# A change to a kernel

A Trainium2 kernel in raw Bass. Each change is traced through the code before it is run; then its result is given, and at the end why.

## The inputs

From the reference program:

~~~python
kernel_name = 'mk_adaln_d1_jaxref_r8_9634cd'
_drawn_inputs = setup_inputs
def setup_inputs(seed: int=0):
    np.random.seed(seed)
    _w = jnp.asarray
    def _L0_attn_setup():
        import jax, jax.numpy as jnp
        import numpy as np
        HIDDEN = 256
        NUM_HEADS = 16
        HEAD_DIM = 128
        WINDOW_SIZE = 64
        NUM_GLOBAL = 16
        SCALING = HEAD_DIM ** (-0.5)
        def _sliding_mask(q_len: int, kv_len: int) -> jnp.ndarray:
            q_pos = jnp.arange(q_len)[:, None]
            kv_pos = jnp.arange(kv_len)[None, :]
            half_window = WINDOW_SIZE // 2
            local = jnp.abs(q_pos - kv_pos) < half_window
            glob = (q_pos < NUM_GLOBAL) | (kv_pos < NUM_GLOBAL)
            mask = local | glob
            return jnp.where(mask, 0.0, -jnp.inf).astype(jnp.float32)
        key = jax.random.key(seed)
        ks = jax.random.split(key, 5)
        std = HIDDEN ** (-0.5)
        hidden_states = jax.random.normal(ks[0], (1, 512, HIDDEN), dtype=jnp.float32)
        Wq = jax.random.normal(ks[1], (HIDDEN, NUM_HEADS * HEAD_DIM), dtype=jnp.float32) * std
        Wk = jax.random.normal(ks[2], (HIDDEN, NUM_HEADS * HEAD_DIM), dtype=jnp.float32) * std
        Wv = jax.random.normal(ks[3], (HIDDEN, NUM_HEADS * HEAD_DIM), dtype=jnp.float32) * std
        Wo = jax.random.normal(ks[4], (NUM_HEADS * HEAD_DIM, HIDDEN), dtype=jnp.float32) * std
        return {'hidden_states': hidden_states, 'Wq': Wq, 'Wk': Wk, 'Wv': Wv, 'Wo': Wo}
    _L0_attn_in = _L0_attn_setup()
    def _L0_ffn_setup():
        import jax, jax.numpy as jnp
        import numpy as np
        DIM_IN = 256
        DIM_HIDDEN = 1024
        key = jax.random.key(seed)
        k_x, k_g, k_u, k_d = jax.random.split(key, 4)
        s_in = 1.0 / np.sqrt(DIM_IN)
        s_hid = 1.0 / np.sqrt(DIM_HIDDEN)
        x = jax.random.normal(k_x, (4, 256, DIM_IN), dtype=jnp.float32)
        w_gate = jax.random.uniform(k_g, (DIM_HIDDEN, DIM_IN), jnp.float32, -s_in, s_in)
        w_up = jax.random.uniform(k_u, (DIM_HIDDEN, DIM_IN), jnp.float32, -s_in, s_in)
        w_down = jax.random.uniform(k_d, (DIM_IN, DIM_HIDDEN), jnp.float32, -s_hid, s_hid)
        return {'x': x, 'w_gate': w_gate, 'w_up': w_up, 'w_down': w_down}
    _L0_ffn_in = _L0_ffn_setup()
    _L0_c = _w((lambda *s: np.random.randn(*s).astype(np.float32) * 0.05)(4, 256))
    _L0_wmod = _w((lambda *s: np.random.randn(*s).astype(np.float32) * 0.05)(256, 6 * 256) * 256 ** (-0.5))
    _d = {'L0_attn_hidden_states': _L0_attn_in['hidden_states'], 'L0_attn_Wq': _L0_attn_in['Wq'], 'L0_attn_Wk': _L0_attn_in['Wk'], 'L0_attn_Wv': _L0_attn_in['Wv'], 'L0_attn_Wo': _L0_attn_in['Wo'], 'L0_ffn_w_gate': _L0_ffn_in['w_gate'], 'L0_ffn_w_up': _L0_ffn_in['w_up'], 'L0_ffn_w_down': _L0_ffn_in['w_down'], 'L0_c': _L0_c, 'L0_wmod': _L0_wmod}
    _x0 = _d['L0_attn_hidden_states']
    _d['L0_attn_hidden_states'] = jax.random.normal(jax.random.fold_in(jax.random.key(seed), 1), (4, 256, 256), dtype=_x0.dtype)
    del _x0
    return _d
def setup_inputs(seed=0):
    import zlib
    import numpy as np
    out = dict(_drawn_inputs(seed))
    spreads = {}
    factors = {}
    for name, (base, spread) in spreads.items():
        noise = np.random.default_rng([zlib.crc32(name.encode()), seed]).standard_normal(out[name].shape)
        drawn = base * np.exp(spread * noise) if base else spread * noise
        out[name] = jnp.asarray(drawn.astype(out[name].dtype))
    for name, factor in factors.items():
        out[name] = (out[name] * factor).astype(out[name].dtype)
    return out
~~~

## The kernel

This version passes the check below. Parts that the changes do not touch are left out, as marked.

~~~python
import concourse.bass as bass
from concourse import mybir
from contextlib import ExitStack
F32 = mybir.dt.float32
F32R = mybir.dt.float32r
I32 = mybir.dt.int32
ALU = mybir.AluOpType
ACT = mybir.ActivationFunctionType
B, S, D = 4, 256, 256
H, DH = 16, 128
F = 1024
P = 128
KT = D // P
NT = B * S // P
HALF = B * S // 2
GLOBAL = 16
WINDOW = 32
SCALE = DH ** -0.5
EPS = 1e-5
MASKED = -1e30
GATE_MIN = 0.25
ROOT_GUESS = float(0x5F3759DF)
REACH = P + GLOBAL + WINDOW
FAR = REACH - P
PAIRS = H // 2
UNITS = 2 * B
CHUNKS = 6
NM = F // P
GROUPS = NM // 2
SLOTS = 12
FFN_W = 3 * KT * F
FFN_STEP = FFN_W // PAIRS
FFN_PARTS = 3
def chunks_of(i, first_pair, last_pair):
    if last_pair:
        return ([i] if i < CHUNKS else []), 0
    return ([0], [1, 2], [3], [4, 5])[i % 4], (0 if first_pair and i < 4 else 1)
def token_order():
    return list(range(GLOBAL, GLOBAL + P)) + list(range(GLOBAL)) + list(range(GLOBAL + P, S))
PAIR_W = 2 * 2 * KT * DH + KT * 2 * DH + 2 * D
def adaln_block_kernel(nc, x, wattn, wffn, cT, wmod, mask, identity, out):
    ctx = ExitStack()
    with ctx:
        def sb(name, shape, dt=F32):
            return ctx.enter_context(nc.sbuf_tensor(name, shape, dt))
        def sem(name):
            return ctx.enter_context(nc.semaphore(name))
        x_sb = sb("x_sb", [P, NT, D])
        cT_sb = sb("cT_sb", [P, KT, B])
        wmod_sb = sb("wmod_sb", [P, KT, 6 * D])
        mask_sb = sb("mask_sb", [P, REACH + S])
        ident = sb("ident", [P, P])
        silu_c = sb("silu_c", [P, 3, KT * B])
        mod_rows = sb("mod_rows", [B, 6 * D])
        modT = sb("modT", [P, 4, KT, B])
        gates_bc = sb("gates_bc", [P, B, 2, D])
        stats = sb("stats", [P, NT, 6])
        mv = sb("mv", [P, NT, 2])
        root = sb("root", [P, 5, NT])
        haff = sb("haff", [P, 2, KT, S])
        hT = [sb(f"hT_{n}", [P, KT, B * S], F32R) for n in ("hi", "lo")]
        wqk_raw = sb("wqk_raw", [P, 2, 2 * KT * DH])
        wv_raw = sb("wv_raw", [P, KT, 2 * DH])
        wo_raw = sb("wo_raw", [P, 2, D])
        wqk = [sb(f"wqk_{n}", [P, 2, 2, KT, DH], F32R) for n in ("hi", "lo")]
# ... lines 66 to 77 left out
        turn = sb("turn", [P, 1])
        acc = sb("acc", [P, NT, D])
        tanh_g = wmod_sb[:, 0, 0:2 * HALF].rearrange("p (r n) -> p r n", r=2)
        gated = wmod_sb[:, 1, 0:2 * HALF].rearrange("p (r n) -> p r n", r=2)
        def z_rows(layer, t):
            if layer == 0:
                return acc[:, t, :]
            return wmod_sb[:, t // 2 % 2, 2 * HALF + t % 2 * D:2 * HALF + (t % 2 + 1) * D]
        def gated_slot(part, g):
            g = g % SLOTS
            if g < 8:
                return qkT[part][:, g // 4, g // 2 % 2, g % 2, :]
            return v[part][:, 2 * (g - 8):2 * (g - 8) + 2, :].rearrange("p a b -> p (a b)")
        bank = [ctx.enter_context(nc.psum_tensor(f"bank{i}", [P, 512], F32)) for i in range(8)]
# ... lines 92 to 97 left out
        gates_dram = nc.dram_tensor("gates_scratch", [B, 2 * D], F32).ap()
        x_in = [sem(f"x_in{i}") for i in range(2)]
        ident_in, mask_in, c_in = sem("ident_in"), sem("mask_in"), sem("c_in")
# ... lines 101 to 104 left out
        mod_psum = sem("mod_psum")
        mod_copied = sem("mod_copied")
        modT_psum, modT_ready = sem("modT_psum"), sem("modT_ready")
        gates_row, gates_out, gates_in = sem("gates_row"), sem("gates_out"), sem("gates_in")
        chain_v = sem("chain_v")
        chain_g = sem("chain_g")
# ... lines 111 to 113 left out
        zT_ready = sem("zT_ready")
        haff_ready = sem("haff_ready")
        hT_hi, hT_ready = sem("hT_hi"), sem("hT_ready")
# ... lines 117 to 130 left out
        def f(ap):
            return ap.bitcast(F32)
        def halves(pe, psum, a, b, first, last):
            (a_hi, a_lo), (b_hi, b_lo) = a, b
            pe.matmul(psum, a_hi, b_hi, start=first, stop=False)
            pe.matmul(psum, a_hi, b_lo, start=False, stop=False)
            return pe.matmul(psum, a_lo, b_hi, start=False, stop=last)
        @block.sync
        def _(sp):
            def load_x(half):
                tiles = slice(4 * half, 4 * half + 4)
                sp.dma_start(x_sb[:, tiles, :], x[:, tiles, :]).then_inc(x_in[half], 16)
            def load(pair, raw, start, width, arrived):
                sp.dma_start(raw, wattn[:, bass.ds(pair * PAIR_W + start, width)]).then_inc(arrived, 16)
            def load_qk(pair):
                load(pair, wqk_raw[:, :, :].rearrange("p a n -> p (a n)"), 0, 4 * KT * DH, wqk_in)
            def load_v(pair):
                load(pair, wv_raw[:, :, :].rearrange("p a n -> p (a n)"), 4 * KT * DH, 2 * KT * DH, wv_in)
            def load_o(pair):
                load(pair, wo_raw[:, :, :].rearrange("p a n -> p (a n)"), 6 * KT * DH, 2 * D, wo_in)
            def load_ffn(pair):
                sp.dma_start(wffn_raw[:, :], wffn[:, bass.ds(pair * FFN_STEP, FFN_STEP)]).then_inc(wffn_in, 16)
            load_x(0)
            load_qk(0)
            load_x(1)
            load_v(0)
            load_o(0)
            load_ffn(0)
            with sp.Fori(1, PAIRS) as pair:
                sp.wait_ge(wqk_split, 2 * pair)
                load_qk(pair)
                sp.wait_ge(wv_split, pair)
                load_v(pair)
                sp.wait_ge(wo_split, pair)
                load_o(pair)
                sp.wait_ge(wffn_split, FFN_PARTS * pair)
                load_ffn(pair)
            for t in range(NT):
                sp.wait_ge(y_ready, t + 1)
                sp.dma_start(out[:, t, :], acc[:, t, :]).then_inc(y_out, 16)
            sp.wait_ge(y_out, NT * 16)
        @block.gpsimd
        def _(pool):
            per_pair = 4 + FFN_PARTS
            def split_step(raw, hi, lo, done, count):
                pool.tensor_scalar(hi, raw, 1.0, 1.0, ALU.mult, ALU.mult).then_inc(chain_p, 1)
                pool.wait_ge(chain_p, count)
                pool.tensor_tensor(lo, raw, f(hi), ALU.subtract).then_inc(done, 1)
            def split_qk(pair, head, count):
                split_step(wqk_raw[:, head, :],
                           wqk[0][:, head, :, :, :].rearrange("p a k n -> p (a k n)"),
                           wqk[1][:, head, :, :, :].rearrange("p a k n -> p (a k n)"), wqk_split, count)
            def split_v(pair, count):
                split_step(wv_raw[:, :, :], wv_s[0][:, :, :], wv_s[1][:, :, :], wv_split, count)
            def split_o(pair, count):
                split_step(wo_raw[:, :, :], wo_s[0][:, :, :], wo_s[1][:, :, :], wo_split, count)
            def split_ffn(pair, part, count):
                w = FFN_STEP // FFN_PARTS
                raw = wffn_raw[:, part * w:(part + 1) * w]
                hi = wffn_s[0][:, bass.ds(pair * FFN_STEP + part * w, w)]
                lo = wffn_s[1][:, bass.ds(pair * FFN_STEP + part * w, w)]
                pool.tensor_copy(hi, raw).then_inc(chain_p, 1)
                pool.wait_ge(chain_p, count)
                pool.tensor_tensor(lo, raw, f(hi), ALU.subtract).then_inc(wffn_split, 1)
            def normalise(n, i):
                pool.wait_ge(rinv_ready, n + 1)
                r = i % 2
                pool.tensor_tensor(prob[:, r, 0, 0:REACH], prob[:, r, 0, 0:REACH],
                                   rinv[:, r, 0:1].broadcast_to([P, REACH]), ALU.mult)
                pool.tensor_scalar(prob[:, r, 1, :], prob[:, r, 1, :], rinv[:, r, 1:2], 1.0,
                                   ALU.mult, ALU.mult).then_inc(softmax_ready, 1)
            pool.memset(prob[:, :, 0, REACH:S], 0.0)
            for part in range(2):
                last = pool.memset(f(pT[part][:, 1, REACH:S]), 0.0)
            last.then_inc(zeros, 1)
            pool.wait_ge(wqk_in, 16)
            split_qk(0, 0, 1)
            split_qk(0, 1, 2)
            pool.wait_ge(wv_in, 16)
            split_v(0, 3)
            pool.wait_ge(zT_ready, B)
            pool.memset(acc[:, :, :], 0.0).then_inc(acc_zero, 1)
            def after_attention(b):
                pool.wait_ge(gates_in, 16)
                pool.wait_ge(outp_added, B * (PAIRS - 1) + b + 1)
                tiles = slice(2 * b, 2 * b + 2)
                g = gates_bc[:, b:b + 1, 0, :].broadcast_to([P, 2, D])
                pool.tensor_tensor(acc[:, tiles, :], acc[:, tiles, :], g, ALU.mult).then_inc(chain_g, 1)
                grown[0] += 1
                pool.wait_ge(chain_g, grown[0])
                pool.tensor_tensor(x_sb[:, tiles, :], x_sb[:, tiles, :], acc[:, tiles, :], ALU.add)\
                    .then_inc(x2_ready, 1)
            grown = [0]
            def pair_of_heads(pair, last_pair):
                base = pair * per_pair + 3
                first_chunk = 12 * pair
                done = 0
                ffn_steps = (1, 2, 6) if last_pair else (1, 6, 7)
                for i in range(UNITS):
                    if i == 1:
                        pool.wait_ge(wffn_in, 16 * (pair + 1))
                    if i == 2 and not last_pair:
                        pool.wait_ge(wqk_in, 16 * (pair + 2))
                        pool.wait_ge(chunk_ready, first_chunk + CHUNKS + 2)
                    if i == 3:
                        pool.wait_ge(wo_in, 16 * (pair + 1))
                        if not (isinstance(pair, int) and pair == 0):
                            pool.wait_ge(outp_ready, B * pair)
                    if i == 4 and not last_pair:
                        pool.wait_ge(chunk_ready, first_chunk + CHUNKS + 4)
                    if i == 5 and not last_pair:
                        pool.wait_ge(wv_in, 16 * (pair + 2))
                        pool.wait_ge(chunk_ready, first_chunk + 2 * CHUNKS)
                    normalise(UNITS * pair + i, i)
                    done += 1
                    if i == 2 and not last_pair:
                        split_qk(pair + 1, 0, base + done)
                    elif i == 3:
                        split_o(pair, base + done)
                    elif i == 4 and not last_pair:
                        split_qk(pair + 1, 1, base + done)
                    elif i == 5 and not last_pair:
                        split_v(pair + 1, base + done)
                    elif i in ffn_steps:
                        split_ffn(pair, ffn_steps.index(i), base + done)
                    else:
                        done -= 1
                    if last_pair and i == 4:
                        after_attention(0)
            pair_of_heads(0, False)
            with pool.Fori(1, PAIRS - 1) as pair:
                pair_of_heads(pair, False)
            pair_of_heads(PAIRS - 1, True)
            after_attention(1)
            after_attention(2)
            for g in range(B * GROUPS):
                pool.wait_ge(gated_hi, g + 1)
                pool.tensor_tensor(gated_slot(1, g), gated[:, g % 2, :], f(gated_slot(0, g)), ALU.subtract)\
                    .then_inc(gated_lo, 1)
                if g == 1:
                    after_attention(3)
        @block.tensor
        def _(pe):
            sc = silu_c[:, 2, :].rearrange("p (k b) -> p k b", b=B)
            def modulation_T(ps):
                pe.wait_ge(wmod_in[0], 16)
                for q in range(2):
                    for m in range(KT):
                        at = (q * KT + m) * B
                        for k in range(KT):
                            last = pe.matmul(ps[:, at:at + B], wmod_sb[:, k, q * D + m * P:q * D + (m + 1) * P],
                                             sc[:, k, :], start=(k == 0), stop=(k == KT - 1))
                last.then_inc(modT_psum, 1)
            def modulation(third, ps):
                pe.wait_ge(wmod_in[1], 16)
                for k in range(KT):
                    last = pe.matmul(ps[0:B, :], sc[:, k, :], wmod_sb[:, k, third * 2 * D:(third + 1) * 2 * D],
                                     start=(k == 0), stop=(k == KT - 1))
                last.then_inc(mod_psum, 1)
            def transpose_modulation(ps):
                for q in range(2):
                    for m in range(KT):
                        col = (3 + q) * D + m * P
                        at = (q * KT + m) * B
                        last = pe.transpose(ps[:, at:at + B], mod_rows[:, col:col + P], ident[0:B, 0:B])
                last.then_inc(modT_psum, 1)
            def transpose_rows(layer, b):
                pe.wait_ge(z_ready, B * layer + b + 1)
                for k in range(KT):
                    for t in range(2):
                        last = pe.transpose(zT_bank[layer][b][:, k * S + t * P:k * S + (t + 1) * P],
                                            z_rows(layer, 2 * b + t)[:, k * P:(k + 1) * P], ident[:, :])
                last.then_inc(zT_ready, 1)
            pe.wait_ge(silu_ready, 1)
            modulation_T(bank[7])
# ... lines 306 to 328 left out
            def weights_for(pair, i):
                def wait():
                    if i == 0 or i == 2:
                        pe.wait_ge(wqk_split, 2 * pair + (1 if i == 0 else 2))
                    if i == 4:
                        pe.wait_ge(wv_split, pair + 1)
                return wait
            def scores(n, c0, i):
                half, head, b = i // 4, i % 2, i // 2 % 2
                pe.wait_ge(chunk_lo, c0 + (2 if head == 0 else 4))
                if not (isinstance(n, int) and n < 2):
                    pe.wait_ge(masked, 2 * (n - 1))
                cols = slice(b * S, (b + 1) * S)
                for t in range(2):
                    last = halves(pe, score_bank[i % 2][:, t * S:(t + 1) * S],
                                  [q[:, half, head, 0, b * S + t * P:b * S + (t + 1) * P] for q in qkT],
                                  [q[:, half, head, 1, cols] for q in qkT], True, True)
                last.then_inc(scores_ready, 1)
            def transpose_probs(n, i):
                pe.wait_ge(softmax_ready, n + 1)
                if not (isinstance(n, int) and n < 1):
                    pe.wait_ge(pT_lo, n)
                pr = prob[:, i % 2, :, :]
                pe.transpose(pT_bank[:, 0:P], pr[:, 0, P:S], ident[:, :])
                pe.transpose(pT_bank[:, P:S], pr[:, 1, P:S], ident[:, :])
                pe.transpose(pT_bank[:, S:S + P], pr[:, 0, 0:P], ident[:, :])
                pe.transpose(pT_bank[:, S + P:S + REACH], pr[0:FAR, 1, 0:P], ident[0:FAR, 0:FAR])\
                  .then_inc(pT_ready, 1)
            def attend(n, c0, i):
                half, head, b = i // 4, i % 2, i // 2 % 2
                pe.wait_ge(chunk_lo, c0 + CHUNKS)
                pe.wait_ge(pT_lo, n + 1)
                if not (isinstance(n, int) and n < 1):
                    pe.wait_ge(oT_lo, n)
                t0 = 4 * half + 2 * b
                for slot, t in ((0, 1), (1, 0)):
                    last = halves(pe, oT_bank[:, 0:S],
                                  [w[:, t0 + t, head * DH:(head + 1) * DH] for w in v],
                                  [p[:, slot, :] for p in pT], slot == 0, slot == 1)
                last.then_inc(oT_ready, 1)
            def project_out(u, n_done, pair, i):
# ... lines 370 to 380 left out
                last.then_inc(outp_ready, 1)
            pe.wait_ge(hT_ready, 2)
            for i in range(CHUNKS):
                chunk(i, weights_for(0, i), 0, i)
                if i == 4:
                    pe.wait_ge(mod_copied, 1)
                if i in (3, 4):
                    transpose_rows(0, i - 1)
            pe.wait_ge(zeros, 1)
            def pair_of_heads(pair, first_pair, last_pair):
                for i in range(UNITS):
                    n = UNITS * pair + i
                    seg = i // 4
                    c0 = 2 * CHUNKS * pair + CHUNKS * seg
                    c_seg = 0 if last_pair else seg
                    c_base, c_pair, c_half = 2 * CHUNKS * pair + CHUNKS * (c_seg + 1), pair + c_seg, 1 - c_seg
                    chunks, early = chunks_of(i, first_pair, last_pair)
                    scores(n, c0, i)
                    if first_pair and i == 0:
                        pe.wait_ge(modT_ready, 1)
                        modulation(2, bank[7])
                        pe.wait_ge(hT_ready, B)
                    if not (first_pair and i < 2):
                        attend(n - 2, c0 if i % 4 > 1 else c0 - CHUNKS, (i - 2) % UNITS)
                    for c in chunks[:early]:
                        chunk(c_base + c, weights_for(c_pair, c), c_half, c)
                    if not (first_pair and i == 0):
                        transpose_probs(n - 1, i - 1)
                    if first_pair and i == 2:
                        pe.wait_ge(mod_copied, 2)
                        transpose_modulation(bank[7])
                    for c in chunks[early:]:
                        chunk(c_base + c, weights_for(c_pair, c), c_half, c)
                    if i % 2 == 0 and not (first_pair and i < 4):
                        project_out(B * pair + (i - 4) // 2, n - 2, pair if i >= 4 else pair - 1, i)
                    if last_pair and i == 7:
                        transpose_rows(1, 0)
# ... lines 418 to 426 left out
            def gate_up(b, j):
                g = GROUPS * b + j
                pe.wait_ge(hT_ready, B + b + 1)
                if g == 0:
                    pe.wait_ge(wffn_split, FFN_PARTS * PAIRS)
                    pe.wait_ge(chunk_lo, 2 * CHUNKS * PAIRS)
                if g == 1:
                    pe.wait_ge(masked, 2 * UNITS * PAIRS)
                if g >= 2:
                    pe.wait_ge(gated_done, g - 1)
                for kind in range(2):
                    for m in range(2):
                        for k in range(KT):
                            col = (kind * KT + k) * F + (2 * j + m) * P
                            last = halves(pe, gu_banks[g % 2][kind][:, m * S:(m + 1) * S],
                                          [w[:, col:col + P] for w in wffn_s],
                                          [t[:, k, b * S:(b + 1) * S] for t in hT], k == 0, k == KT - 1)
                    last.then_inc(gu_ready, 1)
            def down(b, tiles):
                for t in tiles:
                    ps_bank, at = down_bank[2 * b + t]
                    for m in range(NM):
                        g = GROUPS * b + m // 2
                        pe.wait_ge(gated_lo, g + 1)
                        col = 2 * KT * F + m * D
                        tok = slice(m % 2 * S + t * P, m % 2 * S + (t + 1) * P)
                        last = halves(pe, ps_bank[:, at:at + D], [gated_slot(p, g)[:, tok] for p in (0, 1)],
                                      [w[:, col:col + D] for w in wffn_s], m == 0, m == NM - 1)
                last.then_inc(down_ready, 1)
# ... lines 456 to 465 left out
                        pe.wait_ge(haff_ready, B + b + 1)
                        transpose_rows(1, b + 1)
            pe.wait_ge(outp_added, B * PAIRS)
            down(B - 2, (0, 1))
            for t in range(2):
                pe.wait_ge(y_ready, 2 * t + 2)
                down(B - 1, (t,))
        @block.scalar
        def _(act):
            act.dma_start(cT_sb[:, :, :], cT).then_inc(c_in, 16)
            cols = (slice(0, 2 * D), slice(2 * D, 6 * D))
            act.dma_start(wmod_sb[:, :, cols[0]], wmod[:, :, cols[0]]).then_inc(wmod_in[0], 16)
            act.dma_start(ident[:, :], identity).then_inc(ident_in, 16)
            act.wait_ge(c_in, 16)
            act.activation(silu_c[:, 0, :], cT_sb[:, :, :].rearrange("p k b -> p (k b)"), ACT.Exp, scale=-1.0)\
               .then_inc(exp_c, 1)
            act.dma_start(wmod_sb[:, :, cols[1]], wmod[:, :, cols[1]]).then_inc(wmod_in[1], 16)
            act.dma_start(mask_sb[:, :], mask).then_inc(mask_in, 16)
            def modulate(layer, b):
                if layer == 0 and b == 0:
                    act.wait_ge(modT_ready, 1)
                act.wait_ge(zT_ready, B * layer + b + 1)
                if B * layer + b >= 2:
                    act.wait_ge(hT_ready, B * layer + b - 1)
                for k in range(KT):
                    last = act.activation(haff[:, b % 2, k, :], zT_bank[layer][b][:, k * S:(k + 1) * S],
                                          ACT.Identity, scale=modT[:, 2 * layer + 1, k, b:b + 1],
                                          bias=modT[:, 2 * layer, k, b:b + 1])
                last.then_inc(haff_ready, 1)
                act.wait_ge(haff_ready, B * layer + b + 1)
                act.activation(hT[0][:, :, b * S:(b + 1) * S], haff[:, b % 2, :, :], ACT.Copy).then_inc(hT_hi, 1)
            modulate(0, 0)
            modulate(0, 1)
            def chunk_copy(c, half, i):
                act.wait_ge(chunk_ready, c + 1)
                ps = proj_bank[i % 3]
                if i < 4:
                    dst = qkT[0][:, half, i // 2, i % 2, :]
                else:
                    t = 4 * half + 2 * (i - 4)
                    dst = v[0][:, t:t + 2, :].rearrange("p a b -> p (a b)")
                act.activation(dst, ps[:, :], ACT.Copy).then_inc(chunk_hi, 1)
            def exps(n, i):
                for t, width in ((0, REACH), (1, S)):
                    act.wait_ge(masked, 2 * n + t + 1)
                    p = prob[:, i % 2, t, 0:width]
                    act.activation(p, p, ACT.Exp, bias=nmax[:, i % 2, t:t + 1], scale=-1.0,
                                   accum_out=rsum[:, i % 2, t:t + 1]).then_inc(exp_done, 1)
            def pT_copy(n):
                act.wait_ge(pT_ready, n + 1)
                act.activation(pT[0][:, :, :].rearrange("p a b -> p (a b)")[:, 0:S + REACH],
                               pT_bank[:, 0:S + REACH], ACT.Copy).then_inc(pT_hi, 1)
            for i in range(CHUNKS):
                chunk_copy(i, 0, i)
                if i in (3, 4):
                    modulate(0, i - 1)
            act.wait_ge(zeros, 1)
            def oT_unit(pair, j):
                n = UNITS * pair + j
                act.wait_ge(oT_ready, n + 1)
                if not (isinstance(pair, int) and UNITS * pair + j < 4):
                    act.wait_ge(outp_ready, B * pair + j // 2 - 1)
                act.activation(oT[0][:, j % 4, :], oT_bank[:, 0:S], ACT.Copy).then_inc(oT_hi, 1)
            def pair_of_heads(pair, first_pair, last_pair):
                for i in range(UNITS):
                    n = UNITS * pair + i
                    c_seg = 0 if last_pair else i // 4
                    c_base, c_half = 2 * CHUNKS * pair + CHUNKS * (c_seg + 1), 1 - c_seg
                    chunks, early = chunks_of(i, first_pair, last_pair)
                    exps(n, i)
                    if not (first_pair and i < 2):
                        oT_unit(pair, i - 2)
                    for c in chunks[:early]:
                        chunk_copy(c_base + c, c_half, c)
                    if not (first_pair and i == 0):
                        pT_copy(n - 1)
                    for c in chunks[early:]:
                        chunk_copy(c_base + c, c_half, c)
                    if first_pair and i == 4:
                        act.wait_ge(gates_row, 2)
                        g_rows = mod_rows[:, :].rearrange("b (a c d) -> b a c d", a=2, c=3)[:, :, 2, :]
                        act.dma_start(gates_dram.rearrange("b (g d) -> b g d", g=2), g_rows).then_inc(gates_out, 16)
                    if first_pair and i == 6:
                        act.wait_ge(gates_out, 16)
                        act.dma_start(gates_bc[:, :, :, :].rearrange("p b g d -> p (b g d)"),
                                      gates_dram.rearrange("b n -> (b n)").partition_broadcast(P))\
                           .then_inc(gates_in, 16)
            pair_of_heads(0, True, False)
            with act.Fori(1, PAIRS - 1) as pair:
                pair_of_heads(pair, False, False)
            pair_of_heads(PAIRS - 1, False, True)
            modulate(1, 0)
            oT_unit(PAIRS, -2)
            pT_copy(UNITS * PAIRS - 1)
            for g in range(B * GROUPS):
# ... lines 561 to 570 left out
                if g >= SLOTS:
                    act.wait_ge(down_ready, 1)
                act.activation(gated_slot(0, g), gated[:, g % 2, :], ACT.Copy).then_inc(gated_hi, 1)
        @block.vector
        def _(dve):
            chained = [0]
            def link(ins):
                chained[0] += 1
                ins.then_inc(chain_v, 1)
                dve.wait_ge(chain_v, chained[0])
            def ln_stats(t0, n):
                for t in range(t0, t0 + n):
                    last = dve.bn_stats(stats[:, t, :], x_sb[:, t, :])
                link(last)
                for t in range(t0, t0 + n):
                    last = dve.bn_aggr(mv[:, t, :], stats[:, t, :])
                link(last)
                dve.tensor_scalar(root[:, 4, t0:t0 + n], mv[:, t0:t0 + n, 0], -1.0, None, ALU.mult)
                link(dve.tensor_scalar(root[:, 0, t0:t0 + n], mv[:, t0:t0 + n, 1], EPS, None, ALU.add))
            def root_rows(t0, n):
                return [root[:, r, t0:t0 + n] for r in range(4)]
            def root_guess(t0, n):
                var, y, a, _ = root_rows(t0, n)
                link(dve.tensor_scalar(a.bitcast(I32), var.bitcast(I32), 1, None, ALU.logical_shift_right))
                link(dve.tensor_scalar(y.bitcast(I32), a.bitcast(I32), -1.0, ROOT_GUESS, ALU.mult, ALU.add))
            def root_step(t0, n):
                var, y, a, b = root_rows(t0, n)
                link(dve.tensor_tensor(a, y, y, ALU.mult))
                link(dve.scalar_tensor_tensor(b, a, -0.5, var, ALU.mult, ALU.mult))
                link(dve.scalar_tensor_tensor(y, b, 1.5, y, ALU.add, ALU.mult))
            def ln_root(t0, n):
                root_guess(t0, n)
                for _ in range(3):
                    root_step(t0, n)
            def ln_rows(layer, t0, n):
                for t in range(t0, t0 + n):
                    last = dve.tensor_scalar(z_rows(layer, t), x_sb[:, t, :], root[:, 4, t:t + 1],
                                             root[:, 1, t:t + 1], ALU.add, ALU.mult)
                    if t % 2 == 1:
                        last.then_inc(z_ready, 1)
            def h_lo(layer, b):
                dve.wait_ge(hT_hi, B * layer + b + 1)
                dve.tensor_tensor(hT[1][:, :, b * S:(b + 1) * S], haff[:, b % 2, :, :],
                                  f(hT[0][:, :, b * S:(b + 1) * S]), ALU.subtract).then_inc(hT_ready, 1)
            def copy_modulation(third, ps):
                dve.wait_ge(mod_psum, third)
                dve.tensor_copy(mod_rows[:, third * 2 * D:(third + 1) * 2 * D], ps[0:B, :]).then_inc(mod_copied, 1)
            def copy_modT(j, ps):
                dve.wait_ge(modT_psum, j + 1)
                src = ps[:, 0:2 * KT * B].rearrange("p (q k b) -> p q k b", q=2, k=KT)
                dve.tensor_copy(modT[:, 2 * j, :, :], src[:, 0, :, :])
                dve.tensor_scalar(modT[:, 2 * j + 1, :, :], src[:, 1, :, :], 1.0, None, ALU.add)\
                   .then_inc(modT_ready, 1)
            def clamp_gate(which):
                g = mod_rows[:, (3 * which + 2) * D:(3 * which + 3) * D]
                sign, size = haff[0:B, 0, which, :], haff[0:B, 1, which, :]
                dve.tensor_scalar(sign, g, 0.0, 2.0, ALU.is_ge, ALU.mult)
                link(dve.tensor_scalar(size, g, -1.0, GATE_MIN, ALU.mult, ALU.max))
                link(dve.tensor_tensor(size, g, size, ALU.max))
                dve.scalar_tensor_tensor(g, sign, -1.0, size, ALU.add, ALU.mult).then_inc(gates_row, 1)
            dve.wait_ge(exp_c, 1)
            link(dve.tensor_scalar(silu_c[:, 1, :], silu_c[:, 0, :], 1.0, None, ALU.add))
            link(dve.reciprocal(silu_c[:, 0, :], silu_c[:, 1, :]))
            dve.tensor_tensor(silu_c[:, 2, :], silu_c[:, 0, :], cT_sb[:, :, :].rearrange("p k b -> p (k b)"),
                              ALU.mult).then_inc(silu_ready, 1)
            dve.wait_ge(x_in[0], 16)
            ln_stats(0, 4)
            ln_root(0, 4)
            ln_rows(0, 0, 4)
            copy_modT(0, bank[7])
            h_lo(0, 0)
            h_lo(0, 1)
            def chunk_rest(c, half, i):
                dve.wait_ge(chunk_hi, c + 1)
                ps = proj_bank[i % 3]
                if i < 4:
                    hi, lo = (t[:, half, i // 2, i % 2, :] for t in qkT)
                else:
                    t0 = 4 * half + 2 * (i - 4)
                    hi, lo = (t[:, t0:t0 + 2, :].rearrange("p a b -> p (a b)") for t in v)
                dve.tensor_tensor(lo, ps[:, :], f(hi), ALU.subtract).then_inc(chunk_lo, 1)
            def oT_rest(pair, j):
                n = UNITS * pair + j
                dve.wait_ge(oT_hi, n + 1)
                dve.tensor_tensor(oT[1][:, j % 4, :], oT_bank[:, 0:S], f(oT[0][:, j % 4, :]), ALU.subtract)\
                   .then_inc(oT_lo, 1)
            def mask_scores(n, i):
                for t, width in ((0, REACH), (1, S)):
                    dve.tensor_tensor_reduce(out=prob[:, i % 2, t, 0:width],
                                             in0=score_bank[i % 2][:, t * S:t * S + width],
                                             in1=mask_sb[:, t * REACH:t * REACH + width],
                                             scale=-SCALE, scalar=3e38, op0=ALU.add, op1=ALU.min,
                                             accum_out=nmax[:, i % 2, t:t + 1]).then_inc(masked, 1)
            def invert_sums(n, i):
                dve.wait_ge(exp_done, 2 * n + 2)
                dve.reciprocal(rinv[:, i % 2, :], rsum[:, i % 2, :]).then_inc(rinv_ready, 1)
            def pT_rest(n):
                dve.wait_ge(pT_hi, n + 1)
                hi, lo = (t[:, :, :].rearrange("p a b -> p (a b)")[:, 0:S + REACH] for t in pT)
                dve.tensor_tensor(lo, pT_bank[:, 0:S + REACH], f(hi), ALU.subtract).then_inc(pT_lo, 1)
            def add_output(u, b):
                dve.wait_ge(outp_ready, u + 1)
                a = acc[:, 2 * b:2 * b + 2, :]
                dve.tensor_tensor(a, out_bank[:, :].rearrange("p (t d) -> p t d", t=2), a, ALU.add)\
                   .then_inc(outp_added, 1)
            dve.wait_ge(x_in[1], 16)
            ln_stats(4, 4)
            copy_modulation(1, bank[6])
            chunk_rest(0, 0, 0)
            ln_root(4, 4)
            chunk_rest(1, 0, 1)
            ln_rows(0, 4, 4)
            chunk_rest(2, 0, 2)
            chunk_rest(3, 0, 3)
            h_lo(0, 2)
            chunk_rest(4, 0, 4)
            h_lo(0, 3)
            chunk_rest(5, 0, 5)
            dve.wait_ge(zeros, 1)
            dve.wait_ge(mask_in, 16)
            def pair_of_heads(pair, first_pair, last_pair):
                for i in range(UNITS):
                    n = UNITS * pair + i
                    c_seg = 0 if last_pair else i // 4
                    c_base, c_half = 2 * CHUNKS * pair + CHUNKS * (c_seg + 1), 1 - c_seg
                    chunks, early = chunks_of(i, first_pair, last_pair)
                    if not (first_pair and i < 2):
                        dve.wait_ge(pT_ready, n - 1)
                    dve.wait_ge(scores_ready, n + 1)
                    dve.memset(turn[:, :], 0.0)
                    mask_scores(n, i)
                    if last_pair and i == 6:
                        root_guess(0, 2)
                        root_step(0, 2)
                    if last_pair and i == 7:
                        ln_rows(1, 0, 2)
                    invert_sums(n, i)
                    if last_pair and i == 6:
                        root_step(0, 2)
                    if not (first_pair and i < 2):
                        oT_rest(pair, i - 2)
                    if first_pair and i == 0:
                        copy_modulation(2, bank[7])
                    for c in chunks[:early]:
                        chunk_rest(c_base + c, c_half, c)
                    if not (first_pair and i == 0):
                        pT_rest(n - 1)
                    for c in chunks[early:]:
                        chunk_rest(c_base + c, c_half, c)
                    if first_pair and i == 2:
                        copy_modT(1, bank[7])
                        clamp_gate(0)
                    if first_pair and i == 3:
                        clamp_gate(1)
                        dve.wait_ge(acc_zero, 1)
                    if i % 2 == 0 and not (first_pair and i < 4):
                        add_output(B * pair + (i - 4) // 2, (i - 4) // 2 % B)
                    if last_pair and i == 5:
                        dve.wait_ge(x2_ready, 1)
                        ln_stats(0, 2)
                    if last_pair and i == 6:
                        root_step(0, 2)
            pair_of_heads(0, True, False)
            with dve.Fori(1, PAIRS - 1) as pair:
                pair_of_heads(pair, False, False)
            pair_of_heads(PAIRS - 1, False, True)
            oT_rest(PAIRS, -2)
            h_lo(1, 0)
            pT_rest(UNITS * PAIRS - 1)
            add_output(B * PAIRS - 2, 2)
            def finish(t, n):
                ps_bank, at = down_bank[t]
                ps = ps_bank[:, at:at + n * D].rearrange("p (t d) -> p t d", t=n)
                tiles = slice(t, t + n)
                g = gates_bc[:, t // 2:t // 2 + 1, 1, :].broadcast_to([P, n, D])
                link(dve.tensor_tensor(acc[:, tiles, :], ps, g, ALU.mult))
                dve.tensor_tensor(acc[:, tiles, :], acc[:, tiles, :], x_sb[:, tiles, :], ALU.add)\
                   .then_inc(y_ready, n)
            for g in range(B * GROUPS):
                b, j = g // GROUPS, g % GROUPS
                dve.wait_ge(tanh_done, g + 1)
                t = tanh_g[:, g % 2, :]
                link(dve.scalar_tensor_tensor(t, t, 1.0, gu_banks[g % 2][0][:, :], ALU.add, ALU.mult))
                dve.wait_ge(gu_ready, 2 * g + 2)
                if g >= 2:
                    dve.wait_ge(gated_lo, g - 1)
                dve.scalar_tensor_tensor(gated[:, g % 2, :], t, 0.5, gu_banks[g % 2][1][:, :],
                                         ALU.mult, ALU.mult).then_inc(gated_done, 1)
                if g == 0:
                    oT_rest(PAIRS, -1)
# ... lines 761 to 766 left out
                if g == GROUPS + 1:
                    dve.wait_ge(x2_ready, B)
                    ln_stats(4, 4)
                    ln_root(4, 4)
                    dve.wait_ge(zT_ready, B + 2)
                    ln_rows(1, 4, 4)
                if j == 2 and b < B - 1:
# ... lines 774 to 782 left out
_OUTS = [((P, NT, D), "float32")]
def kernel(**inputs):
# ... lines 785 to 789 left out
    def by_partition(w):
        return w.reshape(-1, P, w.shape[1]).transpose(1, 0, 2)
# ... lines 792 to 808 left out
    for name, value in named:
        value = _np.ascontiguousarray(value)
        arrays[f"in_{name}"] = value
        args.append(nc.dram_tensor(f"in_{name}", value.shape, _mybir.dt.from_np(value.dtype),
                                   kind="ExternalInput").ap())
    for i, (shape, dtype) in enumerate(_OUTS):
        args.append(nc.dram_tensor(f"out_{i}", shape, _mybir.dt.from_np(_np.dtype(dtype)),
# ... lines 816 to 822 left out
~~~

## The check

Each version is built for the chip and then run in the instruction-level simulator with its race detector on. The run must end, and the outputs must be finite and agree with the reference within bounds. A version can fail by a data race, a semaphore race, a deadlock, NaN or inf, wrong values, a read of memory that it has not written, or a refusal by the build. The simulator fills memory that was never written with NaN and refuses most reads of bytes that still belong to an earlier tile.

## Change 1, to the kernel above

~~~diff
--- before.py
+++ after.py
@@ -53,6 +53,7 @@
         silu_c = sb("silu_c", [P, 3, KT * B])
         mod_rows = sb("mod_rows", [B, 6 * D])
         modT = sb("modT", [P, 4, KT, B])
+        gate_tmp = sb("gate_tmp", [B, 2, D])
         gates_bc = sb("gates_bc", [P, B, 2, D])
         stats = sb("stats", [P, NT, 6])
         mv = sb("mv", [P, NT, 2])
@@ -150,6 +151,7 @@
                 load(pair, wo_raw[:, :, :].rearrange("p a n -> p (a n)"), 6 * KT * DH, 2 * D, wo_in)
             def load_ffn(pair):
                 sp.dma_start(wffn_raw[:, :], wffn[:, bass.ds(pair * FFN_STEP, FFN_STEP)]).then_inc(wffn_in, 16)
+            sp.dma_start(cT_sb[:, :, :], cT).then_inc(c_in, 16)
             load_x(0)
             load_qk(0)
             load_x(1)
@@ -199,6 +201,24 @@
                                    rinv[:, r, 0:1].broadcast_to([P, REACH]), ALU.mult)
                 pool.tensor_scalar(prob[:, r, 1, :], prob[:, r, 1, :], rinv[:, r, 1:2], 1.0,
                                    ALU.mult, ALU.mult).then_inc(softmax_ready, 1)
+            chained = [0]
+            def link(ins):
+                chained[0] += 1
+                ins.then_inc(chain_g, 1)
+                pool.wait_ge(chain_g, chained[0])
+            def clamp_gate(which):
+                pool.wait_ge(mod_copied, which + 1)
+                g = mod_rows[:, (3 * which + 2) * D:(3 * which + 3) * D]
+                sign, size = gate_tmp[:, 0, :], gate_tmp[:, 1, :]
+                pool.tensor_scalar(size, g, -1.0, GATE_MIN, ALU.mult, ALU.max)
+                link(pool.tensor_scalar(sign, g, 0.0, 2.0, ALU.is_ge, ALU.mult))
+                link(pool.tensor_tensor(size, g, size, ALU.max))
+                link(pool.tensor_scalar(sign, sign, -1.0, 1.0, ALU.add, ALU.mult))
+                pool.tensor_tensor(g, sign, size, ALU.mult).then_inc(gates_row, 1)
+            def h_lo(b):
+                pool.wait_ge(hT_hi, b + 1)
+                pool.tensor_tensor(hT[1][:, :, b * S:(b + 1) * S], haff[:, b % 2, :, :],
+                                   f(hT[0][:, :, b * S:(b + 1) * S]), ALU.subtract).then_inc(hT_ready, 1)
             pool.memset(prob[:, :, 0, REACH:S], 0.0)
             for part in range(2):
                 last = pool.memset(f(pT[part][:, 1, REACH:S]), 0.0)
@@ -208,20 +228,20 @@
             split_qk(0, 1, 2)
             pool.wait_ge(wv_in, 16)
             split_v(0, 3)
-            pool.wait_ge(zT_ready, B)
+            clamp_gate(0)
+            pool.wait_ge(hT_ready, 2)
+            h_lo(2)
+            h_lo(3)
             pool.memset(acc[:, :, :], 0.0).then_inc(acc_zero, 1)
             def after_attention(b):
                 pool.wait_ge(gates_in, 16)
                 pool.wait_ge(outp_added, B * (PAIRS - 1) + b + 1)
                 tiles = slice(2 * b, 2 * b + 2)
                 g = gates_bc[:, b:b + 1, 0, :].broadcast_to([P, 2, D])
-                pool.tensor_tensor(acc[:, tiles, :], acc[:, tiles, :], g, ALU.mult).then_inc(chain_g, 1)
-                grown[0] += 1
-                pool.wait_ge(chain_g, grown[0])
+                link(pool.tensor_tensor(acc[:, tiles, :], acc[:, tiles, :], g, ALU.mult))
                 pool.tensor_tensor(x_sb[:, tiles, :], x_sb[:, tiles, :], acc[:, tiles, :], ALU.add)\
                     .then_inc(x2_ready, 1)
-            grown = [0]
-            def pair_of_heads(pair, last_pair):
+            def pair_of_heads(pair, first_pair, last_pair):
                 base = pair * per_pair + 3
                 first_chunk = 12 * pair
                 done = 0
@@ -234,7 +254,7 @@
                         pool.wait_ge(chunk_ready, first_chunk + CHUNKS + 2)
                     if i == 3:
                         pool.wait_ge(wo_in, 16 * (pair + 1))
-                        if not (isinstance(pair, int) and pair == 0):
+                        if not first_pair:
                             pool.wait_ge(outp_ready, B * pair)
                     if i == 4 and not last_pair:
                         pool.wait_ge(chunk_ready, first_chunk + CHUNKS + 4)
@@ -255,12 +275,14 @@
                         split_ffn(pair, ffn_steps.index(i), base + done)
                     else:
                         done -= 1
+                    if first_pair and i == 0:
+                        clamp_gate(1)
                     if last_pair and i == 4:
                         after_attention(0)
-            pair_of_heads(0, False)
+            pair_of_heads(0, True, False)
             with pool.Fori(1, PAIRS - 1) as pair:
-                pair_of_heads(pair, False)
-            pair_of_heads(PAIRS - 1, True)
+                pair_of_heads(pair, False, False)
+            pair_of_heads(PAIRS - 1, False, True)
             after_attention(1)
             after_attention(2)
             for g in range(B * GROUPS):
@@ -472,7 +494,6 @@
                 down(B - 1, (t,))
         @block.scalar
         def _(act):
-            act.dma_start(cT_sb[:, :, :], cT).then_inc(c_in, 16)
             cols = (slice(0, 2 * D), slice(2 * D, 6 * D))
             act.dma_start(wmod_sb[:, :, cols[0]], wmod[:, :, cols[0]]).then_inc(wmod_in[0], 16)
             act.dma_start(ident[:, :], identity).then_inc(ident_in, 16)
@@ -494,8 +515,13 @@
                 last.then_inc(haff_ready, 1)
                 act.wait_ge(haff_ready, B * layer + b + 1)
                 act.activation(hT[0][:, :, b * S:(b + 1) * S], haff[:, b % 2, :, :], ACT.Copy).then_inc(hT_hi, 1)
+            def copy_modulation(third, ps):
+                act.wait_ge(mod_psum, third)
+                act.activation(mod_rows[:, third * 2 * D:(third + 1) * 2 * D], ps[0:B, :], ACT.Copy)\
+                   .then_inc(mod_copied, 1)
             modulate(0, 0)
             modulate(0, 1)
+            copy_modulation(1, bank[6])
             def chunk_copy(c, half, i):
                 act.wait_ge(chunk_ready, c + 1)
                 ps = proj_bank[i % 3]
@@ -533,6 +559,8 @@
                     c_base, c_half = 2 * CHUNKS * pair + CHUNKS * (c_seg + 1), 1 - c_seg
                     chunks, early = chunks_of(i, first_pair, last_pair)
                     exps(n, i)
+                    if first_pair and i == 0:
+                        copy_modulation(2, bank[7])
                     if not (first_pair and i < 2):
                         oT_unit(pair, i - 2)
                     for c in chunks[:early]:
@@ -612,22 +640,12 @@
                 dve.wait_ge(hT_hi, B * layer + b + 1)
                 dve.tensor_tensor(hT[1][:, :, b * S:(b + 1) * S], haff[:, b % 2, :, :],
                                   f(hT[0][:, :, b * S:(b + 1) * S]), ALU.subtract).then_inc(hT_ready, 1)
-            def copy_modulation(third, ps):
-                dve.wait_ge(mod_psum, third)
-                dve.tensor_copy(mod_rows[:, third * 2 * D:(third + 1) * 2 * D], ps[0:B, :]).then_inc(mod_copied, 1)
             def copy_modT(j, ps):
                 dve.wait_ge(modT_psum, j + 1)
                 src = ps[:, 0:2 * KT * B].rearrange("p (q k b) -> p q k b", q=2, k=KT)
                 dve.tensor_copy(modT[:, 2 * j, :, :], src[:, 0, :, :])
                 dve.tensor_scalar(modT[:, 2 * j + 1, :, :], src[:, 1, :, :], 1.0, None, ALU.add)\
                    .then_inc(modT_ready, 1)
-            def clamp_gate(which):
-                g = mod_rows[:, (3 * which + 2) * D:(3 * which + 3) * D]
-                sign, size = haff[0:B, 0, which, :], haff[0:B, 1, which, :]
-                dve.tensor_scalar(sign, g, 0.0, 2.0, ALU.is_ge, ALU.mult)
-                link(dve.tensor_scalar(size, g, -1.0, GATE_MIN, ALU.mult, ALU.max))
-                link(dve.tensor_tensor(size, g, size, ALU.max))
-                dve.scalar_tensor_tensor(g, sign, -1.0, size, ALU.add, ALU.mult).then_inc(gates_row, 1)
             dve.wait_ge(exp_c, 1)
             link(dve.tensor_scalar(silu_c[:, 1, :], silu_c[:, 0, :], 1.0, None, ALU.add))
             link(dve.reciprocal(silu_c[:, 0, :], silu_c[:, 1, :]))
@@ -675,17 +693,13 @@
                    .then_inc(outp_added, 1)
             dve.wait_ge(x_in[1], 16)
             ln_stats(4, 4)
-            copy_modulation(1, bank[6])
             chunk_rest(0, 0, 0)
             ln_root(4, 4)
+            ln_rows(0, 4, 2)
             chunk_rest(1, 0, 1)
-            ln_rows(0, 4, 4)
-            chunk_rest(2, 0, 2)
-            chunk_rest(3, 0, 3)
-            h_lo(0, 2)
-            chunk_rest(4, 0, 4)
-            h_lo(0, 3)
-            chunk_rest(5, 0, 5)
+            ln_rows(0, 6, 2)
+            for i in range(2, CHUNKS):
+                chunk_rest(i, 0, i)
             dve.wait_ge(zeros, 1)
             dve.wait_ge(mask_in, 16)
             def pair_of_heads(pair, first_pair, last_pair):
@@ -709,8 +723,6 @@
                         root_step(0, 2)
                     if not (first_pair and i < 2):
                         oT_rest(pair, i - 2)
-                    if first_pair and i == 0:
-                        copy_modulation(2, bank[7])
                     for c in chunks[:early]:
                         chunk_rest(c_base + c, c_half, c)
                     if not (first_pair and i == 0):
@@ -719,9 +731,7 @@
                         chunk_rest(c_base + c, c_half, c)
                     if first_pair and i == 2:
                         copy_modT(1, bank[7])
-                        clamp_gate(0)
                     if first_pair and i == 3:
-                        clamp_gate(1)
                         dve.wait_ge(acc_zero, 1)
                     if i % 2 == 0 and not (first_pair and i < 4):
                         add_output(B * pair + (i - 4) // 2, (i - 4) // 2 % B)
~~~

### Trace

1. Hunks in order.
   - New `gate_tmp` [4, 2, 256] fp32.
   - The `cT` load moves from the ACT queue to SP; `c_in` is kept.
   - Pool gains `link` on `chain_g`, `clamp_gate` (waits `mod_copied`, edits `mod_rows`, increments `gates_row`) and `h_lo(b)` (waits `hT_hi`, increments `hT_ready`).
   - Pool prologue: `zT_ready >= B` goes; `clamp_gate(0)`, `hT_ready >= 2`, `h_lo(2)` and `h_lo(3)` come before the acc memset.
   - `after_attention` uses `link`; `pair_of_heads` on Pool gains `first_pair`; `clamp_gate(1)` follows `normalise` 0.
   - ACT takes both `copy_modulation` calls (banks 6 and 7).
   - DVE loses both copies, both clamps, `h_lo(0,2)` and `h_lo(0,3)`; `ln_rows(0,4,4)` is cut in two.

2. Does `gate_tmp` fit? It costs 2048 bytes per partition. The printed tensors through `wqk`, plus `acc`, are 8192+32+12288+1728+512+96+6144+128+8192+192+64+160+4096+16384+4096+2048+2048+8192+8192 = 82784. Declarations in lines 66-77 are left out. Sizes implied by their uses are: `wv_s` 4096, `wo_s` 4096, `wffn_s` 49152, `wffn_raw` 3072, `qkT` 32768, `v` 16384, `prob` 4096, `pT` 4096, `oT` 8192, together 125952. `nmax`, `rsum`, `rinv` and `turn` add about 52. The total is 208788, and 210836 with the new tensor. The Trainium skill's SBUF page gives about 208 KiB usable, 212992 bytes. About 2 KiB remain; the hidden declarations leave a small residual risk.

3. The `cT` move. ACT still runs `act.wait_ge(c_in, 16)` before `Exp`. DVE reads `cT_sb` only after `exp_c`, which follows that wait. There is one DMA on `c_in`, so 16 is its full count.

4. `copy_modulation(1, bank[6])` on ACT. It waits `mod_psum >= 1` and writes `mod_rows` columns 512:1024. The PE call of `modulation(1, ...)` is in left-out lines before the chunk loop. Could PE need something ACT has not yet done? ACT has already run `modulate(0,0)` and `modulate(0,1)`, so `hT_hi` reaches 2 and DVE can give `hT_ready` 2. PE can therefore enter its chunks, and its explicit wait `mod_copied >= 1` at i == 4 is met by ACT. There is no cycle.

5. Is bank 6 reused too early? Formerly `z_ready` 3 implied that DVE had copied it; ACT copies it now. `transpose_rows(0, 2)` runs after chunk 3, before the explicit `mod_copied` wait. Bank names and part of `chunk` are left out. Chunk 3 reuses `proj_bank[0]`, which DVE reads in `chunk_rest(0)`. That step needs `chunk_hi` 1, incremented after ACT's bank-6 copy in ACT's FIFO. A wait protecting reuse of that bank therefore also covers the copy. `transpose_rows(0, 3)` has the explicit wait. Nothing printed shows a race.

6. `copy_modulation(2, bank[7])` on ACT at i = 0. PE issues `scores(0)`, waits `modT_ready` 1 and writes bank 7. ACT runs `exps(0)`, which needs only `masked` 1 and 2 from DVE, then waits `mod_psum` 2. PE's next bank-7 write is `transpose_modulation` after `mod_copied >= 2`. DVE's `copy_modT(1)` waits `modT_psum` 2. The accesses to bank 7 stay serial.

7. Do removed DVE waits expose `wmod_sb`? Layer 1 `z_rows` overwrite columns 1024:1536, which `modulation(2)` reads. DVE writes them at the last pair, after many `scores_ready` waits, and PE matmuls complete in program order. The old read is long finished.

8. `clamp_gate(0)` on Pool. `mod_copied >= 1` covers the copy of 512:1024, and the gate is 512:768. `size` is written unlinked, `sign` linked with count 1; then `size` max (2), `sign` affine (3), and the final product. Is unlinked `size` complete when read? The GPSIMD page says cores run independently, yet each core takes the instructions in sequence. Both writes lie on partitions 0-3, core 0, so completion of `sign` follows `size`. The max after the wait reads finished bytes.

9. The arithmetic: `sign` becomes 2 or 0, then +1 or -1; `size` is max(g, max(-g, 0.25)). The product equals the old fused form. Operands are SBUF only, legal for Pool, and all start at partition 0.

10. `clamp_gate(1)` waits `mod_copied` 2, made after the copy of 1024:1536; the gate is 1280:1536. PE concurrently reads 768:1280 in `transpose_modulation`, which is disjoint. ACT's second copy, 1024:1536, is disjoint from `clamp_gate(0)`'s 512:768. Its link counts are 4, 5, 6. `after_attention` then uses 7 to 10; no `link` call is traced in the Fori body. `gates_row` reaches 2 for ACT's wait at i == 4, and Pool has needed only `normalise(0)`.

11. Reuse of `gate_tmp`: `clamp_gate(1)` overwrites bytes that the first final product read. The same core reads them in order, and linked split steps and h_lo work separate them. `normalise` 0 also waits on ACT and DVE work.

12. `h_lo(2)` waits `hT_ready` 2 and `hT_hi` 3. The third `hT_hi` needs `transpose_rows(0,2)`, which needs `z_ready` 3, now given after `ln_rows(0,4,2)` at t = 5. t = 7 gives 4. Weight splits for chunks 0-5 precede these waits on Pool, so PE can reach both transposes. ACT's `modulate(0,2)` and `modulate(0,3)` need `hT_ready` 1 and 2, from DVE alone. No cycle.

13. Mixed writers of `hT_ready`: DVE gives 1 and 2, Pool 3 and 4, DVE 5 onward. Could Pool meet a wait meant for DVE? Pool waits for 2 before its first increment. Could DVE's fifth overtake Pool's fourth? PE waits `hT_ready >= B` in pair 0, and DVE follows later `scores_ready` values long before `h_lo(1,0)`. Every step is ordered.

14. `haff`: Pool reads slots 0 and 1 for b = 2 and 3. `modulate(1,0)` waits 3, and `modulate(1,1)` waits 4 by its formula. The old clamp scratch in `haff` is gone, so no writer remains unprotected there.

15. Can the acc memset hit `z_rows` of layer 0 now that `zT_ready >= B` is removed? `h_lo(3)` waits `hT_hi` 4. ACT gives that after its `zT_ready` 4 wait, so all PE transposes have read acc. DVE writes of acc precede those. DVE's first `add_output` still waits `acc_zero`.

16. The riskiest new access is Pool's acc memset without its direct wait, closed by `pool.wait_ge(hT_hi, b + 1)` with b = 3. Bank 6 reuse and SBUF space rest partly on unprinted lines but close on what is visible. No fault is found; the forecast is a pass.

Verdict before the run: it passes the check (chance of passing: 86 in 100).

### Result

The version was refused by the build.

~~~text
AssertionError: tensor_tensor on nc.gpsimd: max with in0 dt.float32, in1 dt.float32 and out dt.float32 has no Pool-engine datapath: with a floating-point out the Pool engine runs only pow, or add, subtract and mult on floating-point inputs (neuron-cc: NCC_IBIR766 "the Pool engine only supports pow/add/subtract/mult for float TensorTensor", or NCC_IXCG966 / NCC_IXCG083 when in0 is a 32- or 64-bit integer); use nc.vector.tensor_tensor
  line 827, in kernel: adaln_block_kernel(nc, *args)
  line 174, in adaln_block_kernel: @block.gpsimd
  line 231, in _: clamp_gate(0)
  line 215, in clamp_gate: link(pool.tensor_tensor(size, g, size, ALU.max))
~~~

## Trying a fix

The build refuses line 215, `link(pool.tensor_tensor(size, g, size, ALU.max))`, reached from `clamp_gate(0)` at line 231. With a floating-point output, Pool's `tensor_tensor` runs only pow, add, subtract and mult. Change 1 carried this `max` of two tensors over from DVE. Step 9 called the operations legal for Pool from the operands' memory alone. The repair must form max(|g|, 0.25) without a tensor-tensor `max` and stay on Pool. Making `sign` +1 or -1 first gives `g * sign` = |g| exactly, and a `tensor_scalar` `max` against `GATE_MIN` then clamps it. Moving the step back to DVE would undo the change's purpose. Every other printed Pool `tensor_tensor` uses mult, subtract or add, so this is the only such slip.

~~~diff
--- before.py
+++ after.py
@@ -211,8 +211,8 @@
                 g = mod_rows[:, (3 * which + 2) * D:(3 * which + 3) * D]
                 sign, size = gate_tmp[:, 0, :], gate_tmp[:, 1, :]
-                pool.tensor_scalar(size, g, -1.0, GATE_MIN, ALU.mult, ALU.max)
                 link(pool.tensor_scalar(sign, g, 0.0, 2.0, ALU.is_ge, ALU.mult))
-                link(pool.tensor_tensor(size, g, size, ALU.max))
                 link(pool.tensor_scalar(sign, sign, -1.0, 1.0, ALU.add, ALU.mult))
+                link(pool.tensor_tensor(size, g, sign, ALU.mult))
+                link(pool.tensor_scalar(size, size, 1.0, GATE_MIN, ALU.mult, ALU.max))
                 pool.tensor_tensor(g, sign, size, ALU.mult).then_inc(gates_row, 1)
             def h_lo(b):
~~~

Both tensor-tensor steps in `clamp_gate` are now mult, and the `tensor_scalar` pairs already stood ahead of the refused line. Every dependent step is linked. The two clamps raise `chain_g` to 8 and `after_attention` continues from 9 to 12, with the counts kept by `link`. Space is unchanged. Later build checks and the moved waits have not yet run, so a hidden second fault, perhaps through left-out lines, is the main risk. Chance of passing: 85 in 100.

The patched version failed with a data race.

~~~text
RaceCondition: Single-core race (core 0)
WRITE(gate_tmp) without proper synchronization with prior op READ(gate_tmp) which is Pool instruction #19, but this WRITE is only synchronized with Pool instructions through #18.
Prior Instruction I-136 :  PL TensorTensor wait:S[chain_g]>=4 out=[dt.float32@mod_rows_set+512:[[1536, 4], [1, 256]]] in=[dt.float32@gate_tmp_set:[[512, 4], [1, 256]], dt.float32@gate_tmp_set+256:[[512, 4], [1, 256]]] op=AluOpType.mult  update:S[gates_row]++1
Current Instruction I-147 :  PL TensorScalarPtr wait:S[mod_copied]>=2 out=[dt.float32@gate_tmp_set:[[512, 4], [1, 256]]] in=[dt.float32@mod_rows_set+1280:[[1536, 4], [1, 256]], 0, 2] op0=AluOpType.is_ge reverse0=False op1=AluOpType.mult reverse1=False apply_transpose=False is_tensor_scalar_addr=False is_scalar_tensor_tensor=False is_tensor_tensor_scan=False negate_second_output=False  update:S[chain_g]++1
~~~

### A second try, on top of the first

The first fault is gone: the `max` refusal no longer appears, and a data race that it hid now shows. I-136 is the final product of `clamp_gate(0)`, Pool instruction #19. It reads both halves of `gate_tmp` and increments `gates_row`. I-147 opens `clamp_gate(1)` by writing the first half, `sign`, synchronised with Pool only through #18. The earlier `link` and split waits stop before the product, and the `h_lo` and `normalise` waits do not cover it. Step 11 accepted core order and those waits. Change 1 set this off by sharing `gate_tmp` between two calls. The repair must order the write after that read's completion. Waiting for `gates_row` 1 before the second call does so; a second scratch would cost another 2048 bytes per partition.

~~~diff
--- before.py
+++ after.py
@@ -209,4 +209,6 @@
             def clamp_gate(which):
                 pool.wait_ge(mod_copied, which + 1)
+                if which > 0:
+                    pool.wait_ge(gates_row, which)
                 g = mod_rows[:, (3 * which + 2) * D:(3 * which + 3) * D]
                 sign, size = gate_tmp[:, 0, :], gate_tmp[:, 1, :]
~~~

`clamp_gate(0)` gives `gates_row` 1 from the very product that read `gate_tmp`, so `clamp_gate(1)` writes only after it. No deadlock follows, as that product comes earlier on Pool. The second increment comes after this wait, and ACT still waits for 2. No space is added and `chain_g` counts stay. A further race among the moved accesses or in left-out lines remains possible. Chance of passing: 83 in 100.

The patched version passed the check.

The run confirms both patches: the build accepts the rearranged clamp, and the `gates_row` wait closes the reported race; the patched version was not run on a chip. The first try's "Every dependent step is linked" was false: nothing ordered the second call's first write after the final product's read. The first try was also wrong that the `tensor_scalar` pairs already stood ahead of the refused line: the `ALU.add`, `ALU.mult` pair stood after it, and the build first reached that pair in the first try. The work stays on Pool; each clamp now has four linked steps instead of three.

## Why change 1 failed

The rule comes from the build: with a floating-point output, Pool's `tensor_tensor` runs only pow, or add, subtract and mult on floating-point inputs, so a `max` of two float tensors has no form there. The maximum was protected before the change by standing on DVE.

The second fault has its own rule: between two Pool compute instructions the race detector requires a wait or an explicit drain that covers an earlier read before its bytes are overwritten. Both accesses lie on partitions 0 to 3 of operands that start at partition 0, so one Q7 core makes them, and by the Trainium skill's GPSIMD page a core starts an instruction only when it has finished its share of the one before. The run therefore shows what the detector requires, and does not show that a chip would have gone wrong there. Previously each DVE clamp had its own `which` row of `haff`, so the two calls shared no scratch bytes.

On a chip. The build refuses this version, so no program exists and nothing reaches a chip.

The trace in hindsight. Step 9 went wrong: "Operands are SBUF only, legal for Pool". It checked memory and start partition, and assumed that an ALU operation legal on DVE is legal on Pool in the same instruction form. The printed code gave a clue: every printed Pool `tensor_tensor` in the passing kernel uses `ALU.mult`, `ALU.add` or `ALU.subtract`, and the float maximum stood on DVE.

Step 11 is also false where it says that linked split steps separate the two uses of `gate_tmp`. Between the two `clamp_gate` calls stand `h_lo(2)`, `h_lo(3)`, the `acc` memset and `normalise` 0. No split step lies there, and none of those waits covers the final product of `clamp_gate(0)`. The first try's run showed that the race detector objects; the patched version waits on `gates_row` there.

Step 8 rested an unlinked `size` write on `sign`'s increment. The first try removed that write, so no run tested that step's verdict.

To carry over. When float elementwise work moves from DVE to Pool, check each ALU operation together with its instruction form: here a two-tensor `max` was refused, while `max` against a constant in `tensor_scalar` was built and passed. When two calls then share a scratch tensor, name the wait that covers the first call's last read.
